# A change to a kernel

A Trainium2 kernel in Tile for eight cores. Each change is traced through the code before it is run; then its result is given, and at the end why.

## The inputs

From the reference program:

~~~python
kernel_name = 'mk_macaron_d1_jaxref_r8_0dc3fc'
~~~

The reference program's inputs, by name, type and shape, before any split over the cores:

~~~text
L0_attn_hidden_states: bfloat16 [16, 256, 128]
L0_attn_Wq: bfloat16 [128, 128]
L0_attn_Wk: bfloat16 [128, 128]
L0_attn_Wv: bfloat16 [128, 128]
L0_attn_Wo: bfloat16 [128, 128]
L0_ffn_gate_w: bfloat16 [8, 128]
L0_ffn_expert_bias: bfloat16 [8]
L0_ffn_w1: bfloat16 [8, 128, 352]
L0_ffn_w2: bfloat16 [8, 352, 128]
L0_ffn_w3: bfloat16 [8, 128, 352]
~~~

## The kernel

This version passes the check below.

~~~python
import numpy as np
import concourse.tile as tile
import concourse.bass as bass
from concourse import mybir
from concourse.masks import make_identity
BF = mybir.dt.bfloat16
F32 = mybir.dt.float32
I32 = mybir.dt.int32
ACTF = mybir.ActivationFunctionType
ALU = mybir.AluOpType
AX = mybir.AxisListType
ET = mybir.EngineType
NE, D, HID = 8, 128, 352
KC = (128, 128, 96)
EPS = 1e-5
LNEXP = "natural_log_exp_and_others"
def input_shard_spec():
    return {"L0_attn_hidden_states": (("core_a", "core_b", "hbm"), None, None)}
def constants():
    t = np.zeros((128, 30), np.float32)
    for p in range(128):
        t[p, (p % 32) // 8] = 1.0
        t[p, 4:12] = np.arange(8) - 100
        t[p, 12:20] = 8.0 ** np.arange(8)
        t[p, 20] = p if p < 8 else 0
        for e in range(8):
            t[p, 21 + e] = 1.0 if p < e else (-100.0 if p == e else 0.0)
        t[p, 29] = 1.0
    return t
def drive(main, side, every=1):
    for _ in main:
        for _ in range(every):
            next(side, None)
    for _ in side:
        pass
def kernel(tc, ins, outs):
    nc = tc.nc
    x_d = ins["L0_attn_hidden_states"]
    out = outs[0]
    V, S, G, T = nc.vector, nc.scalar, nc.gpsimd, nc.tensor
    tab_d = nc.inline_tensor(constants(), name="ctab")
    with tc.sbuf_pool(name="const", bufs=1) as cp, tc.sbuf_pool(name="work", bufs=1) as wp, \
            tc.psum_pool(name="ps", bufs=1, reuse_waits="tile") as pp_, \
            tc.manual_schedule(engines={ET.PE, ET.DVE, ET.Activation}):
        nbufs = {"S": 3, "a": 2, "m": 1, "o": 1, "y": 1}
        turn = [0]
        def bank(shape, dt, tags):
            turn[0] += 1
            tag = tags[turn[0] % len(tags)]
            return pp_.tile(shape, dt, name="ps_" + tag, tag=tag, bufs=nbufs[tag])
        S.preload_act_table_set(LNEXP)
        xb = cp.tile([128, 4, D], BF, name="xb")
        nc.sync.dma_start(out=xb[:].rearrange("p (b c) d -> p b c d", b=2),
                          in_=x_d.rearrange("b (p c) d -> p b c d", c=2))
        gate = cp.tile([8, D], BF, name="gate")
        nc.scalar.dma_start(out=gate[:], in_=ins["L0_ffn_gate_w"][:, :])
        tab = cp.tile([128, 30], F32, name="tab")
        nc.scalar.dma_start(out=tab[:], in_=tab_d[:, :])
        bias = cp.tile([128, NE], BF, name="bias")
        nc.scalar.dma_start(out=bias[:], in_=ins["L0_ffn_expert_bias"].rearrange("(o e) -> o e", o=1).to_broadcast([128, NE]))
        w1 = cp.tile([128, NE, HID], BF, name="w1")
        w3 = cp.tile([128, NE, HID], BF, name="w3")
        w2 = cp.tile([128, NE, 3, D], BF, name="w2")
        for lo, hi_ in ((0, 4), (4, 8)):
            for t, nm in ((w1, "L0_ffn_w1"), (w3, "L0_ffn_w3")):
                nc.sync.dma_start(out=t[:, lo:hi_, :], in_=ins[nm][lo:hi_, :, :].rearrange("e d h -> d e h"))
            nc.sync.dma_start(out=w2[:, lo:hi_, 0:2, :],
                              in_=ins["L0_ffn_w2"][lo:hi_, 0:256, :].rearrange("e (p k) d -> p e k d", k=2))
            nc.sync.dma_start(out=w2[0:96, lo:hi_, 2, :],
                              in_=ins["L0_ffn_w2"][lo:hi_, 256:352, :].rearrange("e p d -> p e d"))
        wqkvo = cp.tile([128, 4, D], BF, name="wqkvo")
        for i, nm in enumerate(("Wq", "Wk", "Wv", "Wo")):
            nc.sync.dma_start(out=wqkvo[:, i, :], in_=ins["L0_attn_" + nm][:, :])
        ident = cp.tile([128, 128], BF, name="ident")
        make_identity(nc, ident[:])
        epst = cp.tile([128, 1], F32, name="epst")
        G.memset(epst[:], EPS)
        cb = cp.tile([128, 30], BF, name="cb")
        G.tensor_copy(cb[:], tab[:])
        hmask = tab[:, 0:4]
        iota = tab[:, 4:12]
        pow8 = tab[:, 12:20]
        ecol = cb[:, 20:21]
        tri = cb[:, 21:29]
        ones = cb[:, 29:30]
        Pm, us, w8, sT = [], [], [], []
        for b in range(2):
            for lst, n, nm in ((Pm, 8, "Pm"), (us, 1, "us"), (w8, 1, "w8"), (sT, 256, "sT")):
                t = cp.tile([128, n], BF, name="%s%d" % (nm, b))
                G.memset(t[:], 0.0)
                lst.append(t)
        vaug = [cp.tile([128, 2, 16, 9], BF, name="vaug%d" % b) for b in range(2)]
        for b in range(2):
            G.memset(vaug[b][:, :, :, 8:9], 1.0)
        gT = cp.tile([128, 2, NE], BF, name="gT")
        wT = cp.tile([128, 4, D], BF, name="wT")
        hiT = [wp.tile([128, 256], BF, name="hiT%d" % b) for b in range(2)]
        hbs = [[wp.tile([128, 256], BF, name="hb%d%d" % (b, k)) for k in range(3)] for b in range(2)]
        xss = [[wp.tile([128, 256], BF, name="xs%d%d" % (b, i)) for i in range(2)] for b in range(2)]
        x1 = [wp.tile([128, 2, D], F32, name="x1_%d" % b) for b in range(2)]
        x2 = [wp.tile([128, 2, D], F32, name="x2_%d" % b) for b in range(2)]
        kT = [wp.tile([128, 256], BF, name="kT%d" % b) for b in range(2)]
        qm = [wp.tile([128, 4, 256], BF, name="qm%d" % b) for b in range(2)]
        mine = [wp.tile([128, 2, D], BF, name="mine%d" % b) for b in range(2)]
        ofin = [None, None]
        def copy(eng):
            return S.copy if eng is S else eng.tensor_copy
        def rsqrt(var, n, tag):
            v = wp.tile([128, n], F32, name="nv", tag=tag + "nv")
            y = wp.tile([128, n], F32, name="ny", tag=tag + "ny")
            t = wp.tile([128, n], F32, name="nt", tag=tag + "nt")
            G.tensor_scalar(v[:], var, EPS, None, op0=ALU.add)
            G.tensor_scalar(y[:].bitcast(I32), v[:].bitcast(I32), -0.5, 1597463007.0, op0=ALU.mult, op1=ALU.add)
            for _ in range(3):
                G.tensor_tensor(t[:], y[:], y[:], op=ALU.mult)
                G.tensor_tensor(t[:], t[:], v[:], op=ALU.mult)
                G.tensor_scalar(t[:], t[:], -0.5, 1.5, op0=ALU.mult, op1=ALU.add)
                G.tensor_tensor(y[:], y[:], t[:], op=ALU.mult)
            return y
        def rsqrt_act(var, n, tag):
            r = wp.tile([128, n], F32, name="rstd", tag=tag + "rs")
            S.activation(r[:], var, ACTF.Ln, bias=epst[:])
            S.activation(r[:], r[:], ACTF.Exp, scale=-0.5)
            return r
        def ln_stats(x, n, tag):
            st = wp.tile([128, n, 6], F32, name="st", tag=tag + "st")
            mv = wp.tile([128, n, 2], F32, name="mv", tag=tag + "mv")
            for c in range(n):
                V.bn_stats(st[:, c, :], x[:, c, :])
            for c in range(n):
                V.bn_aggr(mv[:, c, :], st[:, c, :])
            return mv
        def gate_prep(tags):
            gs = cp.tile([8, 1], F32, name="gs")
            V.tensor_reduce(gs[:], gate[:], axis=AX.X, op=ALU.add)
            V.tensor_scalar(gs[:], gs[:], 1.0 / D, None, op0=ALU.mult)
            gh = cp.tile([8, 2, D], BF, name="gh")
            V.tensor_scalar(gh[:, 0, :], gate[:], gs[:], None, op0=ALU.subtract)
            V.scalar_tensor_tensor(gh[:, 1, :], gate[:], gs[:], gh[:, 0, :], op0=ALU.subtract, op1=ALU.subtract)
            pg = bank([128, 2, NE], BF, tags)
            for i in range(2):
                T.transpose(pg[:, i, :], gh[:, i, :], ident[0:8, 0:8])
            V.tensor_copy(gT[:], pg[:])
        def router(x, bs, exact, key, tags, ev, res, lazy):
            n = 2 * len(bs)
            c_ = range(n)
            def bc(t):
                return t.unsqueeze(2).to_broadcast([128, n, NE])
            def transposes(srcs, dst):
                pt = bank([128, len(srcs) * 128], BF, tags)
                for i, s in enumerate(srcs):
                    T.transpose(pt[:, i * 128:(i + 1) * 128], s, ident[:])
                copy(ev)(dst, pt[:])
            xT = wp.tile([128, 512], BF, name="xT", tag=key + "xT")
            if exact:
                transposes([x[:, c, :] for c in c_], xT[:])
                mv = ln_stats(x, n, key)
                gate_prep(tags)
            else:
                yield
                xh = wp.tile([128, n, D], BF, name="xh", tag=key + "xh")
                xl = wp.tile([128, n, D], BF, name="xl", tag=key + "xl")
                V.tensor_copy(xh[:], x[:])
                V.tensor_tensor(xl[:], x[:], xh[:], op=ALU.subtract)
                yield
                mv = ln_stats(x, n, key)
                yield
            rstd = rsqrt(mv[:, :, 1], n, key) if lazy else rsqrt_act(mv[:, :, 1], n, key)
            if not exact:
                transposes([xh[:, c, :] for c in c_] + [xl[:, c, :] for c in c_], xT[:])
            yield
            lg = bank([128, n, NE], F32, tags)
            terms = [(0, 0), (0, 1)] + ([] if exact else [(n, 0)])
            for c in c_:
                for i, (off, j) in enumerate(terms):
                    T.matmul(lg[:, c, :], lhsT=xT[:, (c + off) * 128:(c + off + 1) * 128], rhs=gT[:, j, :],
                             start=i == 0, stop=i == len(terms) - 1)
            m = wp.tile([128, n], F32, name="m", tag=key + "m")
            V.tensor_reduce(m[:], lg[:], axis=AX.X, op=ALU.max)
            ez = wp.tile([128, n, NE], F32, name="ez", tag=key + "ez")
            z = wp.tile([128, n, NE], F32, name="z", tag=key + "z")
            V.tensor_tensor(z[:], lg[:], bc(m[:]), op=ALU.subtract)
            V.tensor_tensor(z[:], z[:], bc(rstd[:]), op=ALU.mult)
            hi = wp.tile([128, n, D], BF, name="hi", tag=key + "hi")
            for c in c_:
                V.tensor_scalar(hi[:, c, :], x[:, c, :], mv[:, c, 0:1], None, op0=ALU.subtract)
            yield
            S.activation(ez[:], z[:], ACTF.Exp)
            if key != "r0":
                S.preload_act_table(ACTF.Silu)
            for j, b in enumerate(bs):
                transposes([hi[:, 2 * j + c, :] for c in range(2)], hiT[b][:])
            sm = wp.tile([128, n], F32, name="sm", tag=key + "sm")
            V.tensor_reduce(sm[:], ez[:], axis=AX.X, op=ALU.add)
            sel = wp.tile([128, n, NE], F32, name="sel", tag=key + "sel")
            for c in c_:
                V.scalar_tensor_tensor(sel[:, c, :], bias[:], sm[:, c:c + 1], ez[:, c, :], op0=ALU.mult, op1=ALU.add)
            top = wp.tile([128, n, 8], F32, name="top", tag=key + "top")
            for c in c_:
                V.max(top[:, c, :], sel[:, c, :])
            mk = wp.tile([128, n, NE], BF, name="mk", tag=key + "mk")
            V.tensor_tensor(mk[:], sel[:], top[:, :, 1:2].to_broadcast([128, n, NE]), op=ALU.is_ge)
            rr = wp.tile([128, n], F32, name="rr", tag=key + "rr")
            V.reciprocal(rr[:], sm[:])
            V.tensor_tensor(rr[:], rr[:], rstd[:], op=ALU.mult)
            yield
            pc = bank([8, 2], F32, tags)
            for j in range(len(bs)):
                for c in range(2):
                    T.matmul(pc[:, j:j + 1], lhsT=mk[:, 2 * j + c, :], rhs=ones, start=c == 0, stop=c == 1)
            for j, b in enumerate(bs):
                V.tensor_scalar(us[b][0:8, :], pc[:, j:j + 1], 0.5, None, op0=ALU.is_gt)
            wgt = wp.tile([128, n, NE], BF, name="wgt", tag=key + "wgt")
            for c in c_:
                V.scalar_tensor_tensor(wgt[:, c, :], ez[:, c, :], rr[:, c:c + 1], mk[:, c, :], op0=ALU.mult, op1=ALU.mult)
            yield
            px = bank([8, 2], F32, tags)
            for j, b in enumerate(bs):
                T.matmul(px[:, j:j + 1], lhsT=tri, rhs=us[b][:], start=True, stop=True)
            ps = bank([8, n * 128], BF, tags)
            for c in c_:
                T.transpose(ps[:, c * 128:(c + 1) * 128], wgt[:, c, :], ident[:])
            junk = wp.tile([8, 8], F32, name="junk", tag=key + "junk")
            for j, b in enumerate(bs):
                with nc.allow_low_precision(reason="powers of eight"):
                    V.scalar_tensor_tensor(junk[:], iota[0:8, :], px[:, j:j + 1], pow8[0:8, :],
                                           op0=ALU.is_equal, op1=ALU.mult, accum_out=w8[b][0:8, :])
                V.tensor_scalar(Pm[b][0:8, :], iota[0:8, :], px[:, j:j + 1], None, op0=ALU.is_equal)
            for j, b in enumerate(bs):
                copy(ev)(sT[b][0:8, :], ps[:, j * 256:(j + 1) * 256])
            yield
            pl = bank([1, 4], F32, tags)
            for j, b in enumerate(bs):
                T.matmul(pl[:, 2 * j:2 * j + 1], lhsT=w8[b][:], rhs=ecol, start=True, stop=True)
                T.matmul(pl[:, 2 * j + 1:2 * j + 2], lhsT=us[b][:], rhs=ones, start=True, stop=True)
            li = wp.tile([1, 4], I32, name="li", tag=key + "li")
            V.tensor_copy(li[:, 0:n], pl[:, 0:n])
            for j, b in enumerate(bs):
                res[b] = li[0:1, 2 * j:2 * j + 2]
        why = "expert numbers and their count, made on chip from one-hot rows"
        def scaled(b, i, tags):
            sb = bank([128, 256], F32, tags)
            T.matmul(sb[:], lhsT=Pm[b][:, i:i + 1].to_broadcast([128, 128]), rhs=sT[b][:], start=True, stop=True)
            V.tensor_tensor(xss[b][i % 2][:], hiT[b][:], sb[:], op=ALU.mult)
        def ffn(b, li, tags, yout, nested=False):
            hb = hbs[b]
            scaled(b, 0, tags)
            W = nc.values_load(li[:, 0:1], engines=[ET.PE, ET.DVE, ET.Activation], min_val=0, max_val=8 ** 8 - 1,
                               skip_runtime_bounds_check_because=why)
            ids = [(W >> (3 * i)) & 7 for i in range(8)]
            y = bank([128, 2, D], F32, ["y"])
            yout.append(y)
            def mm2(e, k, first):
                M = KC[k]
                for c in range(2):
                    T.matmul(y[:, c, :], lhsT=hb[k][0:M, c * 128:(c + 1) * 128],
                             rhs=w2[0:M, bass.ds(e, 1), k, :].rearrange("p o d -> p (o d)"),
                             start=first and k == 0 and c == 0, stop=True, skip_group_check=True)
            def block(i):
                for k in range(3):
                    M = KC[k]
                    ab = bank([128, 2, 256], F32, tags)
                    for j, w in enumerate((w1, w3)):
                        wk = w[:, bass.ds(ids[i], 1), k:256:2] if k < 2 else w[:, bass.ds(ids[i], 1), 256:352]
                        T.matmul(ab[0:M, j, :], lhsT=wk.rearrange("p o d -> p (o d)"), rhs=xss[b][i % 2][:], start=True, stop=True)
                    if k == 0 and i < 7:
                        scaled(b, i + 1, tags)
                    if i > 0:
                        mm2(ids[i - 1], k, i == 1)
                    sl = wp.tile([128, 256], BF, name="sl", tag="sl", bufs=3)
                    S.activation(sl[0:M, :], ab[0:M, 0, :], ACTF.Silu)
                    V.tensor_tensor(hb[k][0:M, :], sl[0:M, :], ab[0:M, 1, :], op=ALU.mult)
                    yield
            def rest(i):
                with tc.If(W > 8 ** i - 1):
                    for _ in block(i):
                        pass
                    if i < 7:
                        rest(i + 1)
            yield
            def deep(i):
                with tc.If(W > 8 ** i - 1) as c:
                    for _ in block(i):
                        pass
                    if i < 7:
                        deep(i + 1)
                    else:
                        for k in range(3):
                            mm2(ids[7], k, False)
                with c.Else():
                    for k in range(3):
                        mm2(ids[i - 1], k, False)
            yield from block(0)
            if nested:
                yield from block(1)
                deep(2)
                return
            nu = nc.values_load(li[:, 1:2], engines=[ET.PE], min_val=0, max_val=8, skip_runtime_bounds_check_because=why)
            last = ((W << 3) >> (nu * 3)) & 7
            yield from block(1)
            for i in (2, 3):
                with tc.If(W > 8 ** i - 1):
                    for _ in block(i):
                        pass
                yield
            rest(4)
            yield
            for k in range(3):
                mm2(last, k, False)
        def prep(b, y, tags, ev, lazy):
            V.scalar_tensor_tensor(x1[b][:], y[:], 0.5, xb[:, 2 * b:2 * b + 2, :], op0=ALU.mult, op1=ALU.add)
            mv = ln_stats(x1[b], 2, "at%d" % b)
            if lazy:
                rstd = rsqrt(mv[:, :, 1], 2, "at%d" % b)
            yield
            if not lazy:
                rstd = rsqrt_act(mv[:, :, 1], 2, "at%d" % b)
                yield
            xn = wp.tile([128, 2, D], BF, name="xn", tag="xn", bufs=2)
            for c in range(2):
                V.tensor_scalar(xn[:, c, :], x1[b][:, c, :], mv[:, c, 0:1], rstd[:, c:c + 1], op0=ALU.subtract, op1=ALU.mult)
            yield
            pt = bank([128, 256], BF, tags)
            for c in range(2):
                T.transpose(pt[:, c * 128:(c + 1) * 128], xn[:, c, :], ident[:])
            xnT = wp.tile([128, 256], BF, name="xnT", tag="xnT", bufs=2)
            copy(ev)(xnT[:], pt[:])
            yield
            pq = bank([128, 512], F32, tags)
            T.matmul(pq[:, 0:256], lhsT=wT[:, 0, :], rhs=xnT[:], start=True, stop=True)
            T.matmul(pq[:, 256:512], lhsT=wT[:, 1, :], rhs=xnT[:], start=True, stop=True)
            qT = wp.tile([128, 256], BF, name="qT", tag="qT", bufs=2)
            V.tensor_copy(qT[:], pq[:, 0:256])
            copy(ev)(kT[b][:], pq[:, 256:512])
            for j in range(4):
                V.tensor_scalar(qm[b][:, j, :], qT[:], hmask[:, j:j + 1], None, op0=ALU.mult)
            yield
            pv = bank([128, 2, D], F32, tags)
            for c in range(2):
                T.matmul(pv[:, c, :], lhsT=xnT[:, c * 128:(c + 1) * 128], rhs=wT[:, 2, :], start=True, stop=True)
            V.tensor_copy(vaug[b][:, :, :, 0:8], pv[:].rearrange("p c (h d) -> p c h d", d=8))
        def attn(b):
            tiles = [(n, tci, gi) for n in range(4) for tci in range(2) for gi in range(2)]
            sps, pts = {}, {}
            o = None
            def score(t):
                n, tci, gi = tiles[t]
                g = n % 2 * 2 + gi
                r = slice(32 * g, 32 * g + 32)
                sps[t] = bank([128, 2, 256], F32, ["S"])
                T.matmul(sps[t][:], lhsT=kT[b][r, tci * 128: tci * 128 + 128],
                         rhs=qm[b][r, n // 2 * 2:n // 2 * 2 + 2, :], start=True, stop=True)
            def pv(n, q):
                gi, jj = q // 2, q % 2
                h = 4 * (n % 2 * 2 + gi) + 2 * (n // 2) + jj
                for sc in range(2):
                    for tci in range(2):
                        T.matmul(o[:, sc, h, :], lhsT=pts[n, tci, gi][:, jj, sc * 128:(sc + 1) * 128],
                                 rhs=vaug[b][:, tci, h, :], start=n == 0 and q == 0 and sc == 0 and tci == 0,
                                 stop=tci == 1, skip_group_check=True)
            for t in range(3):
                score(t)
            yield
            for t in range(16):
                n = t // 4
                pe = wp.tile([128, 2, 256], BF, name="pe", tag="pe", bufs=12)
                S.activation(pe[:], sps[t][:], ACTF.Exp, scale=float(1 / np.sqrt(8)))
                pts[tiles[t]] = pe
                if t + 3 < 16:
                    score(t + 3)
                if n > 0:
                    if o is None:
                        o = ofin[b] = bank([128, 2, 16, 9], F32, ["o"])
                    pv(n - 1, t % 4)
                yield
            for q in range(4):
                pv(3, q)
        def tail(b, tags, ev):
            o = ofin[b]
            rl = wp.tile([128, 2, 16, 1], F32, name="rl", tag="rl", bufs=2)
            V.reciprocal(rl[:], o[:, :, :, 8:9])
            ao = wp.tile([128, 2, 16, 8], BF, name="ao", tag="ao", bufs=2)
            V.tensor_tensor(ao[:].rearrange("p a h d -> p (a h) d"), o[:].rearrange("p a h d -> p (a h) d")[:, :, 0:8],
                            rl[:].rearrange("p a h d -> p (a h) d").to_broadcast([128, 32, 8]), op=ALU.mult)
            yield
            pt = bank([128, 256], BF, tags)
            for sc in range(2):
                T.transpose(pt[:, sc * 128:(sc + 1) * 128], ao[:, sc, :, :].rearrange("p h d -> p (h d)"), ident[:])
            aoT = wp.tile([128, 256], BF, name="aoT", tag="aoT", bufs=2)
            copy(ev)(aoT[:], pt[:])
            yield
            py = bank([128, 2, D], F32, tags)
            for sc in range(2):
                T.matmul(py[:, sc, :], lhsT=aoT[:, sc * 128:(sc + 1) * 128], rhs=wT[:, 3, :], start=True, stop=True)
            V.tensor_tensor(x2[b][:], py[:], x1[b][:], op=ALU.add)
        def chain(*gens):
            for g in gens:
                yield from g
        def step(g, n=1):
            for _ in range(n):
                next(g, None)
        wide = ["S", "S", "S", "a", "a"]
        busy = ["m", "a", "a"]
        r1 = {}
        step(router(xb, [0, 1], True, "r1", ["m", "o", "S"], S, r1, False), 99)
        ys, ys2 = [], []
        f0 = ffn(0, r1[0], wide, ys, True)
        step(f0, 4)
        pw = bank([128, 512], BF, ["o"])
        for i in range(4):
            T.transpose(pw[:, i * 128:(i + 1) * 128], wqkvo[:, i, :], ident[:])
        S.copy(wT[:], pw[:])
        step(f0, 3)
        f1 = ffn(1, r1[1], wide, ys2)
        step(f1)
        step(f0)
        p0 = prep(0, ys[0], ["m", "o"], S, True)
        step(f1, 2)
        step(p0)
        step(f1, 5)
        step(p0)
        step(f1)
        step(p0)
        step(f1)
        step(p0, 9)
        a0 = attn(0)
        step(f1)
        S.preload_act_table_set(LNEXP)
        step(a0)
        step(f1)
        p1 = prep(1, ys2[0], busy, V, False)
        r2 = {}
        step(p1)
        step(a0, 2)
        for _ in range(6):
            step(p1)
            step(a0, 2)
        step(p1, 9)
        a1 = attn(1)
        step(a0, 2)
        step(a1)
        step(a0, 2)
        step(a1)
        side = chain(tail(0, busy, V), router(x2[0], [0], False, "r0", busy, V, r2, False))
        for i in range(13):
            step(side)
            step(a1)
        step(side, 99)
        ys, ys2 = [], []
        f0 = ffn(0, r2[0], wide, ys)
        step(f0)
        step(a1, 99)
        S.preload_act_table(ACTF.Silu)
        side = chain(tail(1, ["m", "o"], V), router(x2[1], [1], False, "r2", ["m", "o"], V, r2, True))
        for _ in range(7):
            step(side)
            step(f0)
        step(f0, 3)
        S.preload_act_table_set(LNEXP)
        V.scalar_tensor_tensor(mine[0][:], ys[0][:], 0.5, x2[0][:], op0=ALU.mult, op1=ALU.add)
        step(side, 99)
        f1 = ffn(1, r2[1], wide, ys2, True)
        step(f1, 99)
        V.scalar_tensor_tensor(mine[1][:], ys2[0][:], 0.5, x2[1][:], op0=ALU.mult, op1=ALU.add)
        ov = out.rearrange("(r b) (p c) d -> b r p c d", b=2, c=2)
        for b in range(2):
            every = wp.tile([128, 8, 256], BF, name="every%d" % b)
            with tc.collective(replica_groups=[list(range(8))], shared_outs=[every[:]], sems=1) as cc:
                (recv,) = cc.sems
                cc.remote_dma_broadcast_einops(every[:], mine[b][:].rearrange("p c d -> p (c d)"), remote_sem=recv, repeat="R p f -> S p R f")
                cc.wait_inc(recv, 16, acquire=[every[:]])
            ev_ = every[:].rearrange("p r (c d) -> p r c d", c=2)
            for r in range(8):
                nc.sync.dma_start(out=ov[b, r], in_=ev_[:, r])
~~~

## The check

Each version is built for the chip and then run in the instruction-level simulator with its race detector on. The run must end, and the outputs must be finite and agree with the reference within bounds. A version can fail by a data race, a semaphore race, a deadlock, NaN or inf, wrong values, a read of memory that it has not written, or a refusal by the build. The simulator fills memory that was never written with NaN and refuses most reads of bytes that still belong to an earlier tile. Tile gives a tile its slot at its first write; tiles of one tag take their slots in the order in which the code first writes them, while other ready work may be reordered; a deadlock over slots is found when the kernel is built.

## Change 1, to the kernel above

~~~diff
--- before.py
+++ after.py
@@ -275,11 +275,11 @@
                 with tc.If(W > 8 ** i - 1):
                     for _ in block(i):
                         pass
-                    if i < 7:
+                    if i % 2 == 0:
                         rest(i + 1)
             yield
             def deep(i):
-                with tc.If(W > 8 ** i - 1) as c:
+                with tc.If(W > 8 ** i - 1, preferred_fallthrough_block=False) as c:
                     for _ in block(i):
                         pass
                     if i < 7:
@@ -304,6 +304,8 @@
                         pass
                 yield
             rest(4)
+            yield
+            rest(6)
             yield
             for k in range(3):
                 mm2(last, k, False)
@@ -404,29 +406,31 @@
         r1 = {}
         step(router(xb, [0, 1], True, "r1", ["m", "o", "S"], S, r1, False), 99)
         ys, ys2 = [], []
-        f0 = ffn(0, r1[0], wide, ys, True)
+        f0 = ffn(0, r1[0], wide, ys)
         step(f0, 4)
         pw = bank([128, 512], BF, ["o"])
         for i in range(4):
             T.transpose(pw[:, i * 128:(i + 1) * 128], wqkvo[:, i, :], ident[:])
         S.copy(wT[:], pw[:])
         step(f0, 3)
+        step(f0, 1)
         f1 = ffn(1, r1[1], wide, ys2)
         step(f1)
-        step(f0)
+        step(f0, 1)
+        step(f1, 3)
+        step(f0, 3)
         p0 = prep(0, ys[0], ["m", "o"], S, True)
-        step(f1, 2)
         step(p0)
-        step(f1, 5)
+        step(f1, 3)
         step(p0)
         step(f1)
         step(p0)
         step(f1)
         step(p0, 9)
         a0 = attn(0)
-        step(f1)
+        step(a0)
+        step(f1, 2)
         S.preload_act_table_set(LNEXP)
-        step(a0)
         step(f1)
         p1 = prep(1, ys2[0], busy, V, False)
         r2 = {}
@@ -455,8 +459,11 @@
         for _ in range(7):
             step(side)
             step(f0)
-        step(f0, 3)
+        step(f0, 2)
+        step(side)
+        step(f0, 2)
         S.preload_act_table_set(LNEXP)
+        step(f0)
         V.scalar_tensor_tensor(mine[0][:], ys[0][:], 0.5, x2[0][:], op0=ALU.mult, op1=ALU.add)
         step(side, 99)
         f1 = ffn(1, r2[1], wide, ys2, True)
~~~

### Trace

1. The diff, hunk by hunk.
 - `rest`: `if i < 7` becomes `if i % 2 == 0`, which alters the nesting of the If blocks over `ids[4]` to `ids[7]`.
 - `deep`: the If gains `preferred_fallthrough_block=False`.
 - End of `ffn`: a `yield` and `rest(6)` are added before `mm2(last, ...)`.
 - First half, driver: `f0` drops `nested=True`, and the steps of `f0`, `f1`, `p0` and `a0` are regrouped. Touched are PSUM tags `S` (3 bufs), `a` (2), `m`, `o`, `y` (1 each), `xss`, `hb`, `sl`.
 - Second half, driver: `step(f0, 3)` becomes 2, then one `side`, then 2, then one more after the table preload.

2. Does the new `rest` still reach every expert? `rest(4)` runs block 4 under `W > 4095`; 4 is even, so `rest(5)` follows inside it; 5 is odd and stops. `rest(6)` runs 6, then 7 inside. All four indices appear once. Block 6 needs `xss[b][0]` from `scaled(b, 6)` in block 5. Experts are ranked in ascending order, so the id at any rank of 1 or more is nonzero, and `W > 8**6 - 1` implies `W > 8**5 - 1`. Whenever block 6 runs, block 5 has run; closed by the ordering in `W`.

3. Does `last` agree with the un-nested form for `f0`? `((W << 3) >> (nu * 3)) & 7` with nu = 3 gives `(W >> 6) & 7`, the id at rank 2. With nu = 8, `W << 3` is below 2^27 and the shift is 24, which yields rank 7. The contribution of the last block comes from `mm2(last, k, False)`, and each earlier one from `mm2(ids[i - 1], ...)` in the next block. With nu = 1, though, block 1 still runs: its `mm2(ids[0], k, True)` adds the term of the expert at rank 0, and the last `mm2` multiplies `hb` made from `xss` built with a zero column of `Pm`, so Silu(0) times 0 adds zero. The sum holds.

4. The keyword in `deep` only names a preferred block layout by its wording; the `with c.Else()` body still follows its If. Whether the builder accepts the name is not shown by any printed line, so no verdict rests on it. `deep` is now reached only by the last `f1`.

5. Yields of a non-nested `ffn`, counted: 1 after `scaled` and `y`; 2, 3, 4 for block 0; 5, 6, 7 for block 1; 8 and 9 for the Ifs of 2 and 3; 10 after `rest(4)`; 11 after `rest(6)`; the twelfth call runs the last `mm2` and ends.

6. First `f0`: 4, then 3, then 1 (call 8), then 1 (call 9), then 3 (calls 10, 11, 12). It ends before `p0 = prep(0, ys[0], ...)`, so `ys[0]` is complete when `prep` reads it.

7. Tag `y` has one slot. Can the second `y` block on the first? `f1` runs call 1, then `step(f1, 3)`, calls 2 to 4: block 0 only, which has `if i > 0` before `mm2`, so it writes no `y`. `step(p0)` then reads `ys[0]` in `x1`. Only afterwards does `step(f1, 3)`, calls 5 to 7, write `y` for batch 1. The slot frees before its next first write; closed by the read in `prep` standing ahead of it.

8. Do `f0` and `f1` interleave harmfully in `S` and `a`? Each `ab` is consumed by its Silu and `tensor_tensor` before the block's yield, and each `sb` by the `tensor_tensor` in `scaled`. Nothing in these two tags stays open across a yield. `hb` and `xss` are per batch. No standing holder arises there.

9. `p0`: call 1 gives `x1` and stats, call 2 `xn`, call 3 `xnT`, and `step(p0, 9)` finishes `kT`, `qm`, `vaug`. Its banks are `m` and `o`, each emptied before the next of that tag. By then `f1` has received 1 + 3 + 3 + 1 + 1 = 9 calls, so `rest(4)`, `rest(6)` and the last `mm2` remain.

10. Now `a0 = attn(0)` and at once `step(a0)`. The first call runs `for t in range(3): score(t)`, and each `score` takes `bank([128, 2, 256], F32, ["S"])`. Three tiles are first written into `S`, which has 3 slots. Their readers are `S.activation(pe[:], sps[t][:], ACTF.Exp, ...)`, placed after the `yield`, that is, from the second call of `a0` on, one per call. All three slots stay occupied when the call returns.

11. Next comes `step(f1, 2)`, calls 10 and 11. With `wide = ["S", "S", "S", "a", "a"]` and `tag = tags[turn[0] % len(tags)]`, consecutive banks walk residues mod 5. `rest(4)` takes 4 banks per block (three `ab`, one `sb`), 8 over blocks 4 and 5, so any starting residue gives at least four `S` banks. Within five consecutive banks there are exactly three. So some matmul in `rest(4)` must first write a fourth `S` tile while `sps[0]`, `sps[1]`, `sps[2]` are held.

12. Can a reader of `sps[0]` be scheduled ahead? The Exp for t = 0 is written after `step(f1, 2)`, the LNEXP preload and another `step(f1)`; the next `step(a0, 2)` comes only after `p1`'s first step. PE, DVE and Activation are under `tc.manual_schedule`, so the code order stands on them. Moreover the work of blocks 4 and 5 is inside `tc.If`, and instructions outside an If are not mixed into it. On ACT, the If's Silu precedes Exp; Silu waits for the `ab` matmul; the matmul (or an `sb` matmul ahead of it on PE) waits for the slot; the slot waits for Exp. Under the code order that `tc.manual_schedule` fixes on ACT, Exp cannot overtake. The cycle closes.

13. Was this arrangement absent before? Previously `f1` had made 10 calls, `rest(4)` included, before `a0` was created; its eleventh call only ran `mm2(last)`, which takes no bank. Only then did `step(a0)` open the scores. The swap is what creates the holder. It does not depend on the data: slots are assigned when the kernel is built, whether or not the If is taken.

14. Second half: `f0` receives 1 + 7 + 2 + 2 = 12 calls, ending before `mine[0]`; the extra `step(f0)` finds it exhausted. The eighth `side` call is the router's Exp and gate section for batch 1, with `m` and `o` banks emptied by its own copies and `hiT[1]`, unrelated to `f0`. Nothing is left open there.

15. Weighing: arithmetic, `y` and `last` hold. The certain fault is steps 10 to 12: three `S` slots kept by unread scores while `f1`'s `rest(4)` asks for more `S` slots ahead of the only releasing reads. The build is expected to report a slot deadlock.

Verdict before the run: it deadlocks (chance of passing: 3 in 100).

### Result

The version deadlocked.

~~~text
concourse.bass_interp.DeadlockException: Deadlock detected!
Tile ps_S_711 (needed by I-699, BassTileConditionalBlock from kernel.py::275) is waiting for a slot of tag 'S' of pool 'ps' (bufs=3); all of that tag's slots are held by ps_S_693, ps_S_695, ps_S_697.
If the tiles on a line above must be live at the same time, raise bufs= for their tag or give some of them another tag.
Core 0, ins I-755, BassTileConditionalBlock from kernel.py::275 deadlocked waiting for instruction I-746, InstTensorTensor from kernel.py::272 to complete in instruction I-755
Core 0, ins I-755, BassTileConditionalBlock from kernel.py::275 deadlocked waiting for instruction I-740, InstMatmult from kernel.py::265 to complete in instruction I-755
Core 0, ins I-755, BassTileConditionalBlock from kernel.py::275 deadlocked waiting for instruction I-715, InstMatmult from kernel.py::256 to complete in instruction I-755
Core 0, ins I-755, BassTileConditionalBlock from kernel.py::275 deadlocked waiting for instruction I-734, InstMatmult from kernel.py::256 to complete in instruction I-755
Core 0, ins I-755, BassTileConditionalBlock from kernel.py::275 deadlocked waiting for instruction I-741, InstMatmult from kernel.py::265 to complete in instruction I-755
Core 0, ins I-755, BassTileConditionalBlock from kernel.py::275 deadlocked waiting for instruction I-754, InstTensorTensor from kernel.py::272 to complete in instruction I-755
Core 0, ins I-755, BassTileConditionalBlock fr
~~~

## Trying a fix

Steps 10 to 12 found this: ps_S_693, ps_S_695 and ps_S_697 fit the three unread scores, and ps_S_711, needed by I-699 from line 275, the If of `rest(4)`. A repair must issue `step(f1, 2)` before `step(a0)`; the regrouped calls remain.

~~~diff
--- before.py
+++ after.py
@@ -429,7 +429,7 @@
         step(p0, 9)
         a0 = attn(0)
-        step(a0)
         step(f1, 2)
         S.preload_act_table_set(LNEXP)
+        step(a0)
         step(f1)
         p1 = prep(1, ys2[0], busy, V, False)
~~~

Calls 10 and 11 of `f1` now take and release their `S` tiles before the scores; call 12 takes no bank, and `p1` draws on `m` and `a`. In the second half `f0` starts with two scores of `a1` unread, leaving one `S` slot for `scaled`. Remaining risks are later stages the deadlock hid: two un-nested `ffn` streams keep more register values alive, and the router's Exp now precedes the LNEXP preload. Both seem smaller than the fault removed. Chance of passing: 86 in 100.

The patched version passed the check.

The run confirms that the slot deadlock goes once both If groups precede the scores, and that the later stages named in the forecast hold; the patched version was not run on a chip. "A repair must issue `step(f1, 2)` before `step(a0)`" is too strong: those Ifs need only ask for no `S` slot while three scores stand unread. The patch cures the fault and gives up only the early `step(a0)`.

## Why change 1 failed

The rule comes from the code and the message: while all `bufs` of a tag are held, the first write of a further tile of that tag must not stand, in fixed order, ahead of the only reads that can free one of them. In the passing kernel `rest(4)` was emitted before `a0` was created, and the `f1` call that followed took no bank, so the three scores had tag `S` to themselves until their Exp reads.

On a chip. The build stops while the instructions are being ordered, so no program exists and nothing reaches a chip.

The trace in hindsight. Steps 10 to 12 decided it: three scores held across a yield, then an `S` request inside the If. Step 14 places the eighth `side` call rightly. `tail` yields twice, so call 3 enters the router and ends at its first yield; calls 4, 5, 6 and 7 end at its yields after `xh`/`xl`, `ln_stats`, rstd and z/`hi`; call 8 runs Exp and the choice of experts (`sel`, `top`, `mk`), which the step calls the gate section; `gate_prep` is no part of it, since `exact` is False here. The acceptance of `preferred_fallthrough_block`, left open in step 4, is settled: the patched version keeps it and passes.

To carry over. When driver steps of interleaved generators are reordered, list the PSUM tiles each generator leaves unread at its yield, and check that no other generator asks for the same tag before the code that reads them, unless enough slots of that tag are still free for all that it asks.
